# A change to a kernel

A Trainium2 kernel in raw Bass. Each change is traced through the code before it is run; then its result is given, and at the end why.

## The inputs

From the reference program:

~~~python
kernel_name = 'mk_decoder_preln_d1_seqx_r8_9d40ed'
~~~

The reference program's inputs, by name, type and shape:

~~~text
x: float32 [4, 512, 128]
ctx_1024: float32 [4, 77, 128]
L0_attn_w_norm_in: float32 [128]
L0_attn_conv_w: float32 [128, 4]
L0_attn_conv_b: float32 [128]
L0_attn_wq: float32 [128, 512]
L0_attn_wk: float32 [128, 512]
L0_attn_wv: float32 [128, 1024]
L0_attn_w_out: float32 [1024, 128]
L0_attn_w_spike: float32 [128, 512]
L0_attn_w_au: float32 [128, 64]
L0_attn_b_au: float32 [64]
L0_attn_w_ad: float32 [64, 512]
L0_attn_b_ad: float32 [512]
L0_attn_alpha_spike: float32 [1, 8, 64]
L0_attn_w_beta: float32 [128, 8]
L0_attn_b_beta: float32 [8]
L0_attn_beta_spike: float32 [1, 8, 64]
L0_attn_w_hn: float32 [8, 128]
L0_attn_w_u1: float32 [128, 64]
L0_attn_b_u1: float32 [64]
L0_attn_w_u2: float32 [64, 128]
L0_attn_b_u2: float32 [128]
L0_attn_w_ffn: float32 [128]
L0_attn_w_ff1: float32 [128, 512]
L0_attn_w_ff3: float32 [128, 512]
L0_attn_w_ff2: float32 [512, 128]
L0_xattn_Wq: float32 [128, 1024]
L0_xattn_bq: float32 [1024]
L0_xattn_Wk: float32 [128, 1024]
L0_xattn_bk: float32 [1024]
L0_xattn_Wv: float32 [128, 1024]
L0_xattn_bv: float32 [1024]
L0_xattn_Wo: float32 [1024, 128]
L0_xattn_bo: float32 [128]
L0_xattn_ln_gamma: float32 [128]
L0_xattn_ln_beta: float32 [128]
L0_ffn_k0: bool [256, 512]
L0_ffn_k1: bool [512, 512]
L0_ffn_k2: bool [512, 128]
L0_ffn_s0: float32 []
L0_ffn_s1: float32 []
L0_ffn_s2: float32 []
~~~

## The kernel

This version passes the check below. Parts that the changes do not touch are left out, as marked.

~~~python
from contextlib import ExitStack
import concourse.bass as bass
from concourse import mybir
P = 128
F32 = mybir.dt.float32
U32 = mybir.dt.uint32
U8 = mybir.dt.uint8
ACT = mybir.ActivationFunctionType
ALU = mybir.AluOpType
AX = mybir.AxisListType
VEC = {}
_at = 0
# ... lines 13 to 19 left out
def decoder_kernel(nc, x, ctx_in, vec_in, wq, wk, w_spike, wv, w_out, w_au, w_ad, w_beta, w_u1, w_u2,
                   w_ff1, w_ff3, w_ff2, Wq, Wk, Wv, Wo, k0, k1, k2, out):
    B, T, D = x.shape
    TOK = B * T
    NT = TOK // P
    DK, DV = 64, 128
    HP = wq.shape[1] // P
    C = 64
    NC = T // C
    LEVELS = 6
    R = w_au.shape[1]
# ... lines 31 to 33 left out
    S = ctx_in.shape[1]
# ... lines 35 to 37 left out
    with ctx:
# ... lines 39 to 43 left out
        bank = [banks[:, 512 * i:512 * i + 512] for i in range(8)]
# ... lines 45 to 49 left out
        hT = sb("hT", [P, TOK])
# ... lines 51 to 54 left out
        bdones = sb("bdones", [P, P])
# ... lines 56 to 61 left out
        def region(shape, of=work, cursor=used):
            n = 1
            for s in shape:
                n *= s
            flat = of[:, cursor[0]:cursor[0] + n]
            cursor[0] += n
            assert cursor[0] <= of.shape[1], cursor
            names = "abcd"[:len(shape)]
            if len(shape) == 1:
                return flat
            sizes = {c: s for c, s in zip(names[1:], shape[1:])}
            return flat.rearrange(f"p ({' '.join(names)}) -> p {' '.join(names)}", **sizes)
        def v(name, i=0, rows=P):
            return vec[0:rows, VEC[name][0] + i:VEC[name][0] + i + 1]
# ... lines 76 to 85 left out
        auT = auT_all[0:R]
        kept_end = used[0]
        wq_sb = region([HP, P])
        wk_sb = region([HP, P])
        wsp_sb = region([HP, P])
        wau_sb = region([R])
# ... lines 92 to 116 left out
        with nc.Block() as block:
# ... lines 118 to 131 left out
            def _(gp):
                for s in primed:
                    gp.sem_inc(s, 1)
# ... lines 135 to 138 left out
                gp.memset(bdones[:, :], 1.0).then_inc(consts, 1)
                gp.memset(mask[:, :, :], 0.0).then_inc(consts, 1)
                gp.wait_ge(consts, 6)
                gp.affine_select(out=ident[:, :], in_=ident[:, :], compare_op=ALU.not_equal, fill=1.0,
                                 base=0, pattern=[[-1, P]], channel_multiplier=1).then_inc(consts, 1)
                def keep_block(t, step, n, width, size, done):
                    gp.affine_select(out=t, in_=t, compare_op=ALU.is_ge, fill=0.0, base=0,
                                     pattern=[[-step, n], [0, width]], channel_multiplier=1).then_inc(consts, 1)
                    gp.wait_ge(consts, done + 1)
                    gp.affine_select(out=t, in_=t, compare_op=ALU.is_ge, fill=0.0, base=size - 1,
                                     pattern=[[step, n], [0, width]], channel_multiplier=-1).then_inc(consts, 1)
# ... lines 150 to 162 left out
                gp.memset(wad_sb[R:P], 0.0).then_inc(padded, 1)
                gp.wait_ge(padded, 1)
                gp.memset(auT_all[R:P], 0.0).then_inc(padded, 1)
            N_CONST = 9 + 3 * LEVELS
            @block.vector
            def _(ve):
                ve.wait_ge(x_loaded, 16)
                ve.tensor_reduce(mom[:, 0, :], xn, AX.X, ALU.add).then_inc(vn, 1)
                ve.wait_ge(vn, 1)
                ve.tensor_scalar(mom[:, 5, :], mom[:, 0, :], 1.0 / D, None, ALU.mult).then_inc(vn, 1)
# ... lines 173 to 176 left out
                ve.tensor_reduce(mom[:, 0, :], sqn, AX.X, ALU.add).then_inc(setup, 1)
                ve.wait_ge(setup, 1)
                ve.tensor_scalar(mom[:, 1, :], mom[:, 0, :], 1.0 / D, 1e-5, ALU.mult, ALU.add).then_inc(vn, 1)
                ve.wait_ge(pn, 1)
                ve.tensor_tensor(zn, zn, mom[:, 2, :].unsqueeze(2).broadcast_to([P, NT, D]),
                                 ALU.mult).then_inc(vn, 1)
                ve.wait_ge(vn, 5)
                ve.tensor_tensor(sqn, zn, zn, ALU.mult).then_inc(vn, 1)
                ve.wait_ge(vn, 6)
                ve.tensor_reduce(mom[:, 0, :], sqn, AX.X, ALU.add).then_inc(vn, 1)
                ve.wait_ge(vn, 7)
                ve.tensor_scalar(mom[:, 3, :], mom[:, 0, :], 1.0 / D, 1e-6, ALU.mult, ALU.add).then_inc(vn, 1)
                ve.wait_ge(pn, 2)
                ve.tensor_tensor(hn, zn, mom[:, 4, :].unsqueeze(2).broadcast_to([P, NT, D]),
                                 ALU.mult).then_inc(vn, 1)
                ve.wait_ge(tr_out, NT // 4)
                ve.wait_ge(w_loaded, 16 * 10)
                for b in range(B):
                    ve.tensor_scalar(conv[:, b], h0T[:, b, 0:T], v("conv_w", 0), v("conv_b"), ALU.mult, ALU.add)\
                        .then_inc(conv_ok, 1)
                for j in range(1, PAD + 1):
                    for b in range(B):
                        ve.wait_ge(conv_ok, B * (j - 1) + b + 1)
                        ve.scalar_tensor_tensor(conv[:, b], h0T[:, b, j:j + T], v("conv_w", j), conv[:, b],
                                                ALU.mult, ALU.add).then_inc(conv_ok, 1)
                for b in range(B):
                    ve.wait_ge(sig_ok, b + 1)
                    ve.tensor_tensor(hT[:, b * T:(b + 1) * T], conv[:, b], sig[:, b], ALU.mult).then_inc(h_ok, 1)
                ve.tensor_copy(wbeta_rep, wbeta_sb.rearrange("p (a b) -> p a b", b=2).unsqueeze(3)
                               .broadcast_to([P, HP, 2, DK])).then_inc(setup, 1)
                for hp in range(HP):
                    ve.tensor_scalar(bspike_bd[:, hp, :], bdones[:, :], v("beta_spike", hp), None, ALU.mult)\
                        .then_inc(setup, 1)
            @block.scalar
            def _(ac):
                ac.wait_ge(vn, 3)
                ac.activation(sqn, zn, ACT.Square).then_inc(an, 1)
                for n in range(NT // 4):
                    ac.wait_ge(tr_mm, n + 1)
                    ac.copy(zT[:, n * 512:(n + 1) * 512], bank[n][:, :])
                ac.wait_ge(w_loaded, 16 * 10)
                ac.wait_ge(consts, 2)
                for b in range(B):
                    ac.wait_ge(tr_mm, NT // 4 + b + 1)
                    ac.activation(h0T[:, b, PAD:], bank[4 + b][:, :], ACT.Copy, scale=v("w_norm")).then_inc(tr_out, 1)
                for b in range(B):
                    ac.wait_ge(conv_ok, B * PAD + b + 1)
                    ac.activation(sig[:, b], conv[:, b], ACT.Sigmoid).then_inc(sig_ok, 1)
            @block.tensor
            def _(pe):
                pe.wait_ge(consts, N_CONST)
                pe.wait_ge(x_loaded, 16)
                for k, (src, ready) in enumerate(((zn, 5), (hn, 9))):
                    pe.wait_ge(vn, ready)
                    for n in range(NT // 4):
                        for j in range(4):
                            last = pe.transpose(bank[4 * k + n][:, j * P:(j + 1) * P],
                                                src[:, 4 * n + j, :], ident[:, :])
# ... lines 235 to 246 stand in the diff
        SDS = 3
        sd_mm, sd_ok = sem("sd_mm"), sem("sd_ok")
        mconst = sem("mconst")
        au_mm, au_sg, au_ok = sem("au_mm"), sem("au_sg"), sem("au_ok")
        qk_mm, raw_ok, sq_ok = sem("qk_mm"), sem("raw_ok"), sem("sq_ok")
        ss_mm, nrm_ok, nrm_add, nrm_inv = sem("ss_mm"), sem("nrm_ok"), sem("nrm_add"), sem("nrm_inv")
        bc_mm, qk_ok = sem("bc_mm"), sem("qk_ok")
        charged, fired = sem("charged"), sem("fired")
        def qk_dst(j, tok):
            return (qT if j < HP else kT)[:, j % HP, tok]
        def tokens(b):
            return slice(b * T, b * T + T)
        def in_pair(t, k):
            return t.rearrange("p (b t) -> p b t", b=B)[:, :, k * PAIR:(k + 1) * PAIR]
        def charge(ve, t):
            ve.wait_ge(fired, t + 1)
            ve.scalar_tensor_tensor(mem[:, :, t], neg_mem, -0.9, mem[:, :, t], ALU.mult, ALU.add).then_inc(charged, 1)
        def fire(ve, t):
# ... lines 265 to 384 stand in the diff
        def spare_region(shape):
            return region(shape, spare, spare_at)
        W = C // 2
        beta_ring = spare_region([2, HP, TOK // NC])
        EA = spare_region([3, LEVELS + 1, HP, C])
        spk = spare_region([2, B * C])
        zal = spare_region([B * C])
        state = region([B, HP, DV])
        KS = region([2, HP, C])
        KQ = region([4, 2, HP, C])
        res = region([HP, DV])
        X = region([HP, C])
        XT = region([2, HP, C])
        Z = region([LEVELS - 1, HP, C])
        KSn = region([2, HP, C])
        U = region([HP, DV])
        On = region([HP, DV])
        al0 = region([B * C])
        be0 = region([B * C])
        decay = region([B, HP])
        tot_two = [[None] + [region([HP, C >> l]) for l in range(1, LEVELS)] for _ in range(2)]
        late_mask = region([LEVELS, W])
        eye = region([C])
# ... lines 408 to 413 left out
        diag_out, level_at = psL[:, :, 0:C], psL[:, :, C:2 * C]
        value_out, ksn_out = psR[:, :, 0:DV], psR[:, :, DV:DV + C]
# ... lines 416 to 450 left out
        head_rows = [slice(C * par, C * par + C) for par in range(2)]
# ... lines 452 to 459 left out
        x0_out = psZX[:, 0:HP * C].rearrange("p (a t) -> p a t", a=HP)
        crossed = [(par, 2 * ((par + swap) % 2) + s) for s in range(2) for swap in range(2) for par in range(2)]
        def from_head(par, hp):
            return head_rows[par], hp
        def to_time(par, hp):
            return head_rows[hp // 2], 2 * par + hp % 2
        class Round:
            def __init__(self, it):
                c = it // B
                self.it, self.b = it, it % B
                self.tok = slice(self.b * T + c * C, self.b * T + c * C + C)
                self.c = c
                self.two, self.three, self.four = it % 2, it % 3, it % 4
                self.chunk = slice(self.b * C, self.b * C + C)
        class Gate:
            def __init__(self, n):
                self.n, self.c, self.hp, self.two = n, n // HP, n % HP, n % 2
            def tokens(self, t):
                return t.rearrange("p (b t) -> p b t", b=B)[:, :, self.c * C:self.c * C + C]
        def by_chunk(t):
            return t.rearrange("p (b t) -> p b t", b=B)
        GATES = NC * HP
        QUARTER = C // HP
        def rounds(body):
            def at_round(i):
                return Round(i) if 0 <= i < ROUNDS else None
# ... lines 486 to 492 stand in the diff
        with nc.Block() as block:
            @block.gpsimd
            def _(gp):
                for t in (state, EA, Z):
                    gp.memset(t, 0.0).then_inc(zeroed, 1)
                gp.wait_ge(zeroed, 3)
                gp.wait_ge(folded, NFOLD)
                for slot in range(3):
                    gp.tensor_copy(EA[:, slot, 0], eye.unsqueeze(1).broadcast_to([P, HP, C])).then_inc(zeroed, 1)
# ... lines 502 to 505 left out
                def keys(n):
# ... lines 507 to 509 left out
                    gp.tensor_tensor(KS[:, n.two], kT[:, :, n.tok], beta_ring[:, n.c % 2, :, n.chunk], ALU.mult)\
                        .then_inc(keys_ok, 1)
                def products(n):
# ... lines 513 to 518 left out
                    gp.tensor_tensor(tot_of[1], a[:, :, :, 0], a[:, :, :, 1], ALU.mult).then_inc(tot_ok, 1)
                    for l in range(1, NTOT):
                        pairs = tot_of[l].rearrange("p a (j s) -> p a j s", s=2)
                        gp.wait_ge(tot_ok, n.it * NTOT + l)
                        gp.tensor_tensor(tot_of[l + 1], pairs[:, :, :, 0], pairs[:, :, :, 1], ALU.mult)\
# ... lines 524 to 527 left out
                    gp.tensor_tensor(decay[:, n.b, :], tot_of[NTOT][:, :, 0], tot_of[NTOT][:, :, 1],
                                     ALU.mult).then_inc(dec_ok, 1)
                def root(n):
                    gp.wait_ge(o_sq, n.it + 1)
                    gp.tensor_tensor(ms[:, 0, :], ms[:, 0, :], ms[:, 3, :], ALU.add).then_inc(ms_ok, 1)
                    gp.wait_ge(ms_ok, n.it + 1)
                    gp.tensor_tensor(ms[:, 1, :], ms[:, 0, :], ms[:, 2, :], ALU.pow).then_inc(rr_ok, 1)
                def body(prev, cur, nxt, aft, aft2, gate, gate_old, scan):
                    if prev:
                        root(prev)
# ... lines 538 to 542 left out
            def _(ve):
                for l in range(LEVELS):
                    halves = mask[:, l, :].rearrange("p (x j s t) -> p x j s t", x=2, s=2, t=1 << l)[:, :, :, 1, :]
                    ve.tensor_tensor(late_mask[:, l].rearrange("p (j t) -> p j t", t=1 << l), halves[:, 0], halves[:, 1],
                                     ALU.add).then_inc(folded, 1)
                ve.tensor_tensor(eye, ident[:, 0:C], ident[:, C:2 * C], ALU.add).then_inc(folded, 1)
# ... lines 549 to 555 left out
                def scale_query(n):
                    ve.tensor_tensor(KQ[:, n.four, 1], qT[:, :, n.tok], aT[:, :, n.tok], ALU.mult).then_inc(kq_ok, 1)
                def prefix(n, l):
# ... lines 559 to 569 left out
                    ve.tensor_tensor(second, second, by, ALU.mult).then_inc(kq_ok, 1)
                def suffix(n, l):
# ... lines 572 to 580 left out
                    ve.tensor_tensor(first, first, by, ALU.mult).then_inc(ks_ok, 1)
# ... lines 582 to 595 left out
                def add_x(n, l):
                    ve.wait_ge(x_mm, n.it * NX + l)
                    at_ = first_half(X, l)
                    ve.tensor_tensor(at_, at_, packed(psZX, l), ALU.add).then_inc(x_ok, 1)
                def add_xt(n, l):
                    ve.wait_ge(xt_mm, n.it * NINV + l)
                    at_ = second_half(XT[:, n.two], l)
                    ve.tensor_tensor(at_, at_, packed(psXT, l), ALU.add).then_inc(xt_ok, 1)
                def update(n, half):
                    ve.wait_ge(s_dec, n.it + 1)
                    ve.wait_ge(s_mm, n.it + 1)
                    heads = slice(2 * half, 2 * half + 2)
                    ve.tensor_tensor(state[:, n.b, heads, :], state[:, n.b, heads, :], value_out[:, heads], ALU.add)\
                        .then_inc(s_ok, 1)
                def spikes(g):
                    ve.wait_ge(fired, (g.c + 1) * C + 1)
                    if g.n >= 2:
                        ve.wait_ge(beta_mm, g.n - 1)
                    ve.tensor_scalar(by_chunk(spk[:, g.two]), g.tokens(aT[:, g.hp]), 1.0, None, ALU.is_gt)\
                        .then_inc(spk_ok, 1)
                def drive(g):
# ... lines 617 to 620 left out
                    ve.scalar_tensor_tensor(zal, spk[:, g.two], v("alpha_spike", g.hp), psG[:, 0:B * C],
                                            ALU.mult, ALU.add).then_inc(zal_ok, 1)
                def alpha(g):
                    ve.wait_ge(al0_ok, g.n + 1)
                    ve.scalar_tensor_tensor(g.tokens(aT[:, g.hp]), by_chunk(psG[:, B * C:2 * B * C]), 0.0, by_chunk(al0),
                                            ALU.is_equal, ALU.max).then_inc(alpha_ok, 1)
                def beta(g):
# ... lines 628 to 630 left out
                    ve.scalar_tensor_tensor(beta_ring[:, g.c % 2, g.hp], psG[:, B * C:2 * B * C], 0.0, be0,
                                            ALU.is_gt, ALU.mult).then_inc(beta_ok, 1)
                def spike(t, h):
                    if t is not None and h % 2 == 0:
                        charge(ve, t + h // 2)
                    if t is not None and h % 2 == 1:
                        fire(ve, t + h // 2)
                def body(prev, cur, nxt, aft, aft2, gate, gate_old, scan):
                    for l in range(1, NINV + 1):
                        h = 6 * (l - 1)
                        spike(scan, h)
# ... lines 642 to 650 stand in the diff
                        if aft:
                            suffix(aft, l)
                        spike(scan, h + 3)
                        if aft:
                            keep(aft, l)
                        spike(scan, h + 4)
                        if nxt:
                            add_xt(nxt, l)
                        spike(scan, h + 5)
                        if l == 1 and gate:
                            spikes(gate)
                        if l == 2 and gate_old:
                            beta(gate_old)
                        if l == 3 and aft2:
                            scale_key(aft2)
                        if l == 4 and gate:
                            drive(gate)
# ... lines 668 to 673 stand in the diff
                        prefix(aft2, 0)
                        suffix(aft2, 0)
                    spike(scan, 6 * NINV + 1)
                    if aft2:
                        diagonal(aft2)
                        keep(aft2, 0)
                rounds(body)
            @block.tensor
            def _(pe):
                def level(n, l):
# ... lines 684 to 693 left out
                    if l == 0:
                        for head in crossed:
                            (rows, hp), (to, a) = from_head(*head), to_time(*head)
                            pe.matmul(diag_out[to, a], KS[rows, n.two, hp], qT[rows, hp, n.tok],
                                      start=True, stop=True)
                    late = KQ[:, n.four].rearrange("p x a (j s t) -> p a x j s t", s=2, t=1 << l)[:, :, :, :, 1, :]
                    for head in crossed:
                        (rows, hp), (to, a) = from_head(*head), to_time(*head)
                        last = pe.matmul(level_out(l)[to, a], KS[rows, n.two, hp], late[rows, hp],
                                         start=True, stop=True)
                    last.then_inc(lvl_mm, 1)
                def turn_start(n):
                    pe.wait_ge(x_init, n.it + 1)
                    pe.wait_ge(x_ok, n.it * NX)
                    for hp in range(HP):
                        for rows in head_rows:
                            last = pe.matmul(x0_out[rows, hp], XT[rows, n.two, hp], eye[rows], start=True, stop=True)
                    last.then_inc(x0_mm, 1)
                def turn_ks(n):
# ... lines 713 to 716 left out
                    for head in crossed:
                        (rows, hp), (to, a) = from_head(*head), to_time(*head)
                        last = pe.matmul(ksn_out[to, a], KS[rows, n.two, hp], eye[rows], start=True, stop=True)
# ... lines 720 to 749 left out
                def values(n):
                    pe.wait_ge(s_ok, n.it * 2)
                    pe.wait_ge(ksn_ok, min(n.it + 2, ROUNDS))
                    for par in range(2):
                        for half, to in enumerate(head_rows):
                            pe.matmul(value_out[to, 2 * par:2 * par + 2], hT[:, n.tok],
                                      wv_sb[:, 2 * half:2 * half + 2, par, :], start=True, stop=False,
                                      skip_group_check=True)
# ... lines 758 to 772 left out
                def read_state(n, swap):
                    pe.wait_ge(kq_ok, (n.it + 1) * NKQ)
                    if swap:
                        pe.wait_ge(o_half, n.it + 1)
                    elif n.it:
                        pe.wait_ge(yout_ok, n.it * 2)
                    for s in range(2):
                        for par in range(2):
                            hp = 2 * ((par + swap) % 2) + s
                            (rows, hp), (to, a) = from_head(par, hp), to_time(par, hp)
                            last = pe.matmul(o_out[to, a], KQ[rows, n.four, 1, hp], state[rows, n.b, hp, :],
                                             start=s == 0 and not swap, stop=False, skip_group_check=True)
                    last.then_inc(o_old if swap else o_half, 1)
                def spike_sums(g):
# ... lines 787 to 789 left out
                    pe.matmul(psG[:, 0:B * C], wad_sb[:, g.hp, :], g.tokens(auT_all), start=True, stop=True)
                    pe.matmul(psG[:, B * C:2 * B * C], bdones[:, :], spk[:, g.two], start=True, stop=True)\
                        .then_inc(ab_mm, 1)
                def beta_sums(g):
                    pe.wait_ge(alpha_ok, g.n + 1)
                    pe.matmul(psG[:, 0:B * C], wbeta_rep[:, g.hp].rearrange("p a b -> p (a b)"), g.tokens(hT[:, :]),
                              start=True, stop=False, skip_group_check=True)
                    pe.matmul(psG[:, 0:B * C], bspike_bd[:, g.hp, :], spk[:, g.two],
                              start=False, stop=True, skip_group_check=True).then_inc(beta_mm, 1)
                def read_chunk(n):
# ... lines 800 to 802 left out
                    for hp in range(HP):
                        for rows in head_rows:
                            last = pe.matmul(o_out[rows, hp], EA[rows, n.three, LEVELS, hp], U[rows, hp, :],
                                             start=False, stop=True, skip_group_check=True)
                    last.then_inc(o_mm, 1)
                def write_state(n):
                    pe.wait_ge(ksn_ok, n.it + 1)
                    pe.wait_ge(u_ok, n.it + 1)
                    for head in crossed:
                        (to, hp), (rows, a) = from_head(*head), to_time(*head)
                        last = pe.matmul(value_out[to, hp], KSn[rows, n.two, a], U[rows, a, :],
# ... lines 814 to 820 left out
                def body(prev, cur, nxt, aft, aft2, gate, gate_old, scan):
                    for l in range(1, NINV + 1):
                        if nxt:
                            make_z(nxt, l)
                        if l == 1 and gate_old:
                            beta_sums(gate_old)
                        if l == 2 and nxt:
                            turn_ks(nxt)
                        if cur:
                            if l == 3:
                                values(cur)
# ... lines 832 to 838 stand in the diff
                            level(aft, l)
                        if nxt:
                            make_xt(nxt, l)
                        if l == 3 and cur:
                            correct(cur)
                        if l == 3 and prev:
# ... lines 845 to 856 stand in the diff
                rounds(body)
            @block.scalar
            def _(ac):
                def copy_z(n, l):
                    ac.wait_ge(z_mm, n.it * NINV + l)
                    ac.copy(first_half(Z[:, l - 1], l), packed(psZX, l)).then_inc(z_ok, 1)
                def start_xt(n):
                    if n.it == 0:
                        ac.wait_ge(zeroed, NZERO)
                    ac.wait_ge(e_ok, n.it * LEVELS + 1)
                    if n.it >= 2:
                        ac.wait_ge(u_mm, n.it - 1)
                    ac.copy(XT[:, n.two], EA[:, n.three, 0]).then_inc(x_init, 1)
                def copy_start(n):
                    ac.wait_ge(x0_mm, n.it + 1)
                    ac.copy(X, x0_out).then_inc(x0_ok, 1)
                def keep_ks(n):
                    ac.wait_ge(ksn_mm, n.it + 1)
                    ac.copy(KSn[:, n.two], ksn_out).then_inc(ksn_ok, 1)
                def fade(n):
                    ac.wait_ge(dec_ok, n.it + 1)
                    ac.wait_ge(o_old, n.it + 1)
                    for hp in range(HP):
                        last = ac.activation(state[:, n.b, hp, :], state[:, n.b, hp, :], ACT.Copy,
                                             scale=decay[:, n.b, hp:hp + 1])
                    last.then_inc(s_dec, 1)
                def keep_res(n):
                    ac.wait_ge(res_mm, n.it + 1)
                    ac.copy(res, value_out).then_inc(res_ok, 1)
                def keep_u(n):
                    ac.wait_ge(u_mm, n.it + 1)
                    ac.copy(U, value_out).then_inc(u_ok, 1)
                def square(n, a):
# ... lines 890 to 894 left out
                    done = ac.activation(On[:, a, :], o_out[:, a], ACT.Square, scale=DV ** -0.5,
# ... lines 896 to 898 left out
                def normalise(n):
                    ac.wait_ge(rr_ok, n.it + 1)
                    for a in range(HP):
                        last = ac.activation(On[:, a, :], o_out[:, a], ACT.Copy, scale=ms[:, 1, a:a + 1])
                    last.then_inc(on_ok, 1)
                def soft_alpha(g):
# ... lines 905 to 907 left out
                    ac.activation(al0, zal, ACT.Sigmoid, bias=v("b_ad", g.hp)).then_inc(al0_ok, 1)
                def soft_beta(g):
# ... lines 910 to 912 left out
                    ac.activation(be0, psG[:, 0:B * C], ACT.Sigmoid, bias=v("b_beta", g.hp)).then_inc(be0_ok, 1)
                def keep_out(n):
                    ac.wait_ge(yout_mm, n.it + 1)
                    for par, dst in enumerate((qT, kT)):
                        ac.copy(dst[:, :, n.tok].rearrange("p (x s) t -> p s x t", s=2),
                                turned[:, 2 * par:2 * par + 2].rearrange("p s (x t) -> p s x t", x=2))\
                            .then_inc(yout_ok, 1)
                def body(prev, cur, nxt, aft, aft2, gate, gate_old, scan):
                    for l in range(1, NINV + 1):
# ... lines 922 to 925 left out
                        if l == 1 and prev:
                            square(prev, 0)
                            square(prev, 1)
                        if l == 2 and nxt:
                            keep_ks(nxt)
                        if l == 2 and prev:
                            square(prev, 2)
                            square(prev, 3)
                        if l == 3 and prev:
                            normalise(prev)
                        if l == 3 and cur:
# ... lines 937 to 952 stand in the diff
        def late_region(shape):
            return region(shape, late, late_at)
        wff1_sb = late_region([FT * P])
        wff3_sb = late_region([FT * P])
        wff2_sb = late_region([FT, D])
        Wq_sb = late_region([XP, P])
        Wk_sb = late_region([XP, P])
# ... lines 960 to 969 left out
        NTB = T // P
        Q2 = late_region([XP, T])
# ... lines 972 to 977 left out
        VB = region([XH * DK])[0:S]
        PR = region([2, XH, S])
        PT = region([XH, P])[0:S]
        FH = hT[:, :].rearrange("p (f t) -> p f t", f=FT)
        smx = region([2, 3, XH])
        m = [region([T]) for _ in range(7)]
        H1 = Q2[:, 0:F2]
        H2 = Q2[:, F2:2 * F2]
        u1_gate, u1_act = FH[0:R, 0], FH[0:R, 1]
        x_nat = region([T // P, D])
# ... lines 988 to 1015 left out
        with nc.Block() as block:
# ... lines 1017 to 1041 left out
            def _(gp):
                gp.memset(KB, 0.0).then_inc(kb_zero, 1)
                gp.wait_ge(tw, TW_SIGN)
                gp.tensor_scalar(w0_sb, k0_sb, 2.0, -1.0, ALU.mult, ALU.add).then_inc(signs, 1)
                gp.tensor_scalar(w1_sb, k1_sb, 2.0, -1.0, ALU.mult, ALU.add).then_inc(signs, 1)
                gp.tensor_scalar(w2_sb, k2_sb, 2.0, -1.0, ALU.mult, ALU.add).then_inc(signs, 1)
                gp.wait_ge(signs, 3)
                gp.tensor_tensor(w0_sb[:, 0], w0_sb[:, 0], w0_sb[:, 1], ALU.subtract).then_inc(signs, 1)
                gp.tensor_scalar(s0x2, v("s0"), 2.0, None, ALU.mult).then_inc(signs, 1)
                gp.tensor_scalar(s1x2, v("s1"), 2.0, None, ALU.mult).then_inc(signs, 1)
                gp.tensor_tensor(centre_w, ident[:, :], mean_w[:, :], ALU.subtract).then_inc(signs, 1)
                def root(b, k):
                    gp.wait_ge(n_eps, b * NORMS + k + 1)
                    gp.tensor_tensor(stat[:, 1], stat[:, 0], half[:, 0:NTB], ALU.pow).then_inc(n_rs, 1)
# ... lines 1056 to 1067 left out
            def _(pe):
# ... lines 1069 to 1088 left out
                def front_u1(tok):
                    pe.matmul(bank[1][0:R, :], wu1_sb[:, :], zT[:, tok], start=True, stop=True).then_inc(u1_mm, 1)
# ... lines 1091 to 1104 left out
                with pe.Fori(0, B) as b:
# ... lines 1106 to 1117 left out
                    for f in range(FT):
                        pe.wait_ge(ff_ok, b * FT + f + 1)
                        pe.matmul(bank[0][:, :], wff2_sb[:, f, :], FH[:, f, :], start=f == 0, stop=False,
                                  skip_group_check=True)
# ... lines 1122 to 1158 left out
                    for n in range(NTB):
# ... lines 1160 to 1175 left out
                        for h in range(XH):
                            a, par = h // 2, h % 2
# ... lines 1178 to 1221 left out
            def _(ac):
                ac.wait_ge(ctx_mm, 1)
                ac.copy(ctxT, bank[0][:, 0:B * S].rearrange("p (b s) -> p b s", b=B)).then_inc(ctx_ok, 1)
                def square(src):
                    ac.activation(m[1], src, ACT.Square).then_inc(n_sq, 1)
                def front_sig(row):
                    ac.wait_ge(u1_mm, row + 1)
                    ac.activation(u1_gate, bank[1][0:R, :], ACT.Sigmoid, bias=v("b_u1", 0, R)).then_inc(u1_sig, 1)
                def front_gate(row):
                    ac.wait_ge(u2_mm, row + 1)
                    ac.activation(m[2], bank[1][:, :], ACT.Sigmoid, bias=v("b_u2")).then_inc(gate_ok, 1)
# ... lines 1233 to 1239 left out
                with ac.Fori(0, B) as b:
                    for f in range(FT):
# ... lines 1242 to 1246 left out
                        ac.activation(m[5 + f % 2], bank[4 + 2 * (f % 2)][:, :], ACT.Sigmoid).then_inc(ff_sig, 1)
                    ac.wait_ge(n_cen, b * CEN + 1)
                    square(bank[2][:, :])
                    ac.copy(m[0], bank[2][:, :]).then_inc(cen_out, 1)
                    ac.wait_ge(kb_mm, b + 1)
                    for j in range(2):
                        for par in range(2):
                            rows = slice(DK * par, DK * par + DK)
                            for a in range(4):
                                last = ac.activation(KB[rows, 4 * j + a, par, :],
                                                     bank[j][rows, a * S:(a + 1) * S], ACT.Identity,
                                                     bias=vec[rows, VEC["bk"][0] + 4 * j + a:VEC["bk"][0] + 4 * j + a + 1])
                            last.then_inc(kb_ok, 1)
                    ac.copy(cb, ctxT[:, bass.ds(b, 1), :].squeeze(1)).then_inc(cb_ok, 1)
                    for a in range(XP):
                        ac.wait_ge(q2_mm, b * XP + a + 1)
                        ac.activation(Q2[:, a, :], bank[4 + a % 4][:, :], ACT.Identity, bias=v("bq", a)).then_inc(q2_ok, 1)
                    ac.wait_ge(vb_mm, b + 1)
                    for j in range(2):
                        ac.copy(VB[:, j * 512:(j + 1) * 512], bank[2 + j][0:S, :]).then_inc(vb_ok, 1)
                    def exponent(n):
                        ac.wait_ge(sub_ok, at((b * NTB + n) * 3 + 3))
                        ac.activation(PR[:, n % 2], PR[:, n % 2], ACT.Exp, scale=DK ** -0.5).then_inc(exp_ok, 1)
# ... lines 1270 to 1279 left out
                    for n in range(NTB):
                        ac.wait_ge(pv_mm, at(b * NTB + n + 1))
                        for j in range(2):
                            for a in range(4):
                                last = ac.activation(XO[:, 4 * j + a, n * P:(n + 1) * P],
                                                     (bank[3], bank[7])[j][:, a * P:(a + 1) * P], ACT.Identity,
                                                     bias=v("bv", 4 * j + a))
# ... lines 1287 to 1295 left out
                    ac.copy(m[0], bank[2][:, :]).then_inc(cen_out, 1)
# ... lines 1297 to 1299 left out
                    ac.copy(m[0], bank[2][:, :]).then_inc(cen_out, 1)
                    front_gate(b + 1)
                    for f in range(F2):
                        ac.wait_ge(h1_mm, b * F2 + f + 1)
                        ac.activation(H1[:, f, :], bank[4 + f][:, :], ACT.Relu, scale=s0x2).then_inc(h1_ok, 1)
                    for f in range(F2):
                        ac.wait_ge(h2_mm, b * F2 + f + 1)
                        ac.activation(H2[:, f, :], bank[f][:, :], ACT.Relu, scale=s1x2).then_inc(h2_ok, 1)
# ... lines 1308 to 1310 left out
                    ac.copy(m[6], bank[5][:, :]).then_inc(row_done, 1)
            @block.vector
            def _(ve):
                def factors(b, k):
                    ve.wait_ge(n_mm, b * NORMS + k + 1)
                    ve.tensor_scalar(stat[:, 0], bank[3][:, 0:NTB], EPS[k], None, ALU.add).then_inc(n_eps, 1)
# ... lines 1317 to 1323 left out
                def front_act(row):
                    ve.wait_ge(u1_sig, row + 1)
                    ve.scalar_tensor_tensor(u1_act, bank[1][0:R, :], v("b_u1", 0, R), u1_gate,
                                            ALU.add, ALU.mult).then_inc(u1_ok, 1)
                def front_gated(row):
                    ve.wait_ge(gate_ok, row + 1)
                    ve.wait_ge(at_mm, row + 1)
                    ve.tensor_tensor(m[2], m[2], bank[0][:, :], ALU.mult).then_inc(gated, 1)
                def front_y1(row, tok):
                    ve.wait_ge(gated, row + 1)
                    ve.tensor_tensor(m[3], m[2], zT[:, tok], ALU.add).then_inc(y1_ok, 1)
# ... lines 1335 to 1337 left out
                with ve.Fori(0, B) as b:
                    factors(b, 0)
                    ve.scalar_tensor_tensor(m[4], m[3], v("w_ffn"), bank[3][:, :], ALU.mult, ALU.mult).then_inc(n_out, 1)
                    for f in range(FT):
                        g = m[5 + f % 2]
                        ve.wait_ge(ff_sig, b * FT + f + 1)
                        ve.tensor_tensor(g, g, bank[4 + 2 * (f % 2)][:, :], ALU.mult).then_inc(ff_mul, 1)
                        ve.wait_ge(ff_mul, b * FT + f + 1)
                        ve.tensor_tensor(FH[:, f, :], g, bank[5 + 2 * (f % 2)][:, :], ALU.mult).then_inc(ff_ok, 1)
                    ve.wait_ge(ff2_mm, b + 1)
                    ve.tensor_tensor(m[4], m[3], bank[0][:, :], ALU.add).then_inc(x1_ok, 1)
                    factors(b, 1)
                    ve.tensor_tensor(m[3], m[0], bank[3][:, :], ALU.mult).then_inc(n_out, 1)
# ... lines 1351 to 1362 left out
                    def inverse_sum(n):
                        i = b * NTB + n
                        ve.wait_ge(exp_ok, i + 1)
                        ve.tensor_reduce(smx[:, n % 2, 1, :], PR[:, n % 2], AX.X, ALU.add).then_inc(sum_ok, 1)
                        ve.wait_ge(sum_ok, i + 1)
                        ve.reciprocal(smx[:, n % 2, 2, :], smx[:, n % 2, 1, :]).then_inc(inv_ok, 1)
# ... lines 1369 to 1384 left out
                    ve.scalar_tensor_tensor(m[5], bank[0][:, :], v("bo"), m[3], ALU.add, ALU.add).then_inc(wo_ok, 1)
# ... lines 1386 to 1389 left out
                    ve.scalar_tensor_tensor(m[4], m[3], v("ln_beta"), m[4], ALU.add, ALU.add).then_inc(x2_ok, 1)
                    front_act(b + 1)
                    factors(b, 3)
                    ve.tensor_tensor(m[3], m[0], bank[3][:, :], ALU.mult).then_inc(n_out, 1)
# ... lines 1394 to 1397 left out
                    ve.scalar_tensor_tensor(m[5], bank[4][:, :], v("s2"), m[4], ALU.mult, ALU.add).then_inc(y_ok, 1)
_OUT = "out_dram"
def pack_vectors(a, np):
    rows = {
# ... lines 1402 to 1416 left out
    for name, (at, n) in VEC.items():
# ... lines 1418 to 1440 left out
~~~

## The check

Each version is built for the chip and then run in the instruction-level simulator with its race detector on. The run must end, and the outputs must be finite and agree with the reference within bounds. A version can fail by a data race, a semaphore race, a deadlock, NaN or inf, wrong values, a read of memory that it has not written, or a refusal by the build. The simulator fills memory that was never written with NaN and refuses most reads of bytes that still belong to an earlier tile.

## Change 1, to the kernel above

~~~diff
--- before.py
+++ after.py
@@ -235,12 +235,14 @@
                         last.then_inc(tr_mm, 1)
         used[0] = early_end
         NQK = 2 * HP
-        sq_buf = region([2, T])
-        nrm = region([T])[0:2 * NQK]
-        nrm_e = region([T])[0:2 * NQK]
-        au_sig = region([T])[0:R]
-        pick = region([NQK, 2 * NQK])
-        spread = region([NQK, P])[0:2 * NQK]
+        GROUPS = 4
+        ROWS = P // GROUPS
+        sq_buf = region([NQK, T])
+        nrm = region([T])
+        nrm_e = region([T])
+        au_sig = region([2, T])[0:R]
+        pick = region([2, ROWS])
+        spread = region([2, P])
         neg_mem = mom[:, 4, 0:HP * B]
         mem = aT.rearrange("p a (b t) -> p (a b) t", b=B)
         PAIR = T // B
@@ -265,120 +267,144 @@
             ve.wait_ge(charged, t + 1)
             ve.scalar_tensor_tensor(neg_mem, mem[:, :, t], 1.0, mem[:, :, t], ALU.is_gt, ALU.subtract)\
                 .then_inc(fired, 1)
+        group_rows = [slice(ROWS * g, ROWS * g + ROWS) for g in range(GROUPS)]
         with nc.Block() as block:
             @block.vector
             def _(ve):
                 ve.memset(neg_mem, 0.0).then_inc(fired, 1)
                 ve.wait_ge(sd_ok, HP)
-                def scale_group(b, j):
-                    n = b * NQK + j
-                    ve.wait_ge(bc_mm, n + 1)
-                    ve.wait_ge(raw_ok, n + 1)
-                    ve.tensor_tensor(qk_dst(j, tokens(b)), qk_dst(j, tokens(b)), bank[5 + j % 2][:, :], ALU.mult)\
+                def keep_au(b):
+                    ve.wait_ge(au_sg, b + 1)
+                    ve.scalar_tensor_tensor(auT[:, tokens(b)], bank[b][0:R, :], v("b_au", 0, R), au_sig[:, b % 2],
+                                            ALU.add, ALU.mult).then_inc(au_ok, 1)
+                def invert(b):
+                    ve.wait_ge(nrm_ok, b + 1)
+                    if b:
+                        ve.wait_ge(bc_mm, 2 * b)
+                    ve.tensor_scalar(nrm_e, nrm, 1e-6, None, ALU.add).then_inc(nrm_add, 1)
+                    ve.wait_ge(nrm_add, b + 1)
+                    ve.reciprocal(nrm_e, nrm_e).then_inc(nrm_inv, 1)
+                def scale(b, j):
+                    ve.wait_ge(bc_mm, 2 * b + j // GROUPS + 1)
+                    ve.wait_ge(raw_ok, b * NQK + j + 1)
+                    ve.tensor_tensor(qk_dst(j, tokens(b)), qk_dst(j, tokens(b)), bank[4 + j % GROUPS][:, :], ALU.mult)\
                         .then_inc(qk_ok, 1)
                 for b in range(B + 1):
                     for j in range(NQK):
                         if b < B:
-                            for t in range(4 * (b * NQK + j), 4 * (b * NQK + j) + 4):
+                            for t in range(2 * (b * NQK + j), 2 * (b * NQK + j) + 2):
                                 charge(ve, t)
                                 fire(ve, t)
-                        if b < B and j == 2:
-                            ve.wait_ge(au_sg, b + 1)
-                            ve.scalar_tensor_tensor(auT[:, tokens(b)], bank[7][0:R, :], v("b_au", 0, R), au_sig,
-                                                    ALU.add, ALU.mult).then_inc(au_ok, 1)
-                        if b:
-                            scale_group(b - 1, j)
-                    if b < B:
-                        ve.wait_ge(nrm_ok, b + 1)
-                        if b:
-                            ve.wait_ge(bc_mm, b * NQK)
-                        ve.tensor_scalar(nrm_e, nrm, 1e-6, None, ALU.add).then_inc(nrm_add, 1)
-                        ve.wait_ge(nrm_add, b + 1)
-                        ve.reciprocal(nrm_e, nrm_e).then_inc(nrm_inv, 1)
+                        if b == 0 and j < B:
+                            keep_au(j)
+                        if b and j == 1:
+                            invert(b - 1)
+                        if b and j in (3, 4):
+                            scale(b - 1, 2 * (j - 3))
+                            scale(b - 1, 2 * (j - 3) + 1)
+                        if b and j in (6, 7):
+                            scale(b - 1, 2 * (j - 4))
+                            scale(b - 1, 2 * (j - 4) + 1)
             @block.tensor
             def _(pe):
                 for hp in range(HP):
-                    pe.matmul(bank[hp][:, :], wsp_sb[:, hp, :], in_pair(hT[:, :], 0), start=True, stop=True)\
+                    pe.matmul(bank[4 + hp][:, :], wsp_sb[:, hp, :], in_pair(hT[:, :], 0), start=True, stop=True)\
                         .then_inc(sd_mm, 1)
-                pe.wait_ge(mconst, 6)
-                def add_squares(b, j):
-                    pe.wait_ge(sq_ok, b * NQK + j + 1)
-                    if b and j == 0:
-                        pe.wait_ge(nrm_ok, b)
-                    pe.matmul(bank[4][0:2 * NQK, :], pick[:, j, :], sq_buf[:, j % 2, :],
-                              start=j == 0, stop=j == NQK - 1).then_inc(ss_mm, 1)
-                def spread_norm(b, j):
+                for b in range(B):
+                    pe.matmul(bank[b][0:R, :], wau_sb[:, :], hT[:, tokens(b)], start=True, stop=True).then_inc(au_mm, 1)
+                def project(b, j):
                     n = b * NQK + j
+                    if n < 2:
+                        pe.wait_ge(au_ok, n + 1)
+                    else:
+                        pe.wait_ge(sq_ok, n - 1)
+                    pe.matmul(bank[j % 2][:, :], (wq_sb if j < HP else wk_sb)[:, j % HP, :], hT[:, tokens(b)],
+                              start=True, stop=True).then_inc(qk_mm, 1)
+                def drive_later(s):
+                    if s:
+                        pe.wait_ge(sd_ok, HP + s)
+                    else:
+                        pe.wait_ge(au_ok, 3)
+                    pe.matmul(bank[2][:, :], wsp_sb[:, s % HP, :], in_pair(hT[:, :], 1 + s // HP),
+                              start=True, stop=True).then_inc(sd_mm, 1)
+                def sum_squares(b, h):
+                    pe.wait_ge(sq_ok, b * NQK + GROUPS * h + GROUPS)
+                    if h == 0:
+                        if b:
+                            pe.wait_ge(nrm_ok, b)
+                        else:
+                            pe.wait_ge(au_ok, B)
+                            pe.wait_ge(mconst, 10)
+                    for g, rows in enumerate(group_rows):
+                        last = pe.matmul(bank[3][rows, :], pick[:, h, :], sq_buf[:, GROUPS * h + g, :],
+                                         start=h == 0, stop=h == 1, skip_group_check=True)
+                    last.then_inc(ss_mm, 1)
+                def spread_norm(b, h):
                     pe.wait_ge(nrm_inv, b + 1)
-                    if n >= 2:
-                        pe.wait_ge(qk_ok, n - 1)
-                    pe.matmul(bank[5 + j % 2][:, :], spread[:, j, :], nrm_e, start=True, stop=True).then_inc(bc_mm, 1)
+                    pe.wait_ge(sd_ok, HP)
+                    pe.wait_ge(qk_ok, b * NQK + GROUPS * h)
+                    for g, rows in enumerate(group_rows):
+                        last = pe.matmul(bank[4 + g][:, :], spread[rows, h, :], nrm_e[rows, :], start=True, stop=True)
+                    last.then_inc(bc_mm, 1)
                 for b in range(B + 1):
-                    if b < B:
-                        if b:
-                            pe.wait_ge(au_ok, b)
-                        pe.matmul(bank[7][0:R, :], wau_sb[:, :], hT[:, tokens(b)], start=True, stop=True)\
-                            .then_inc(au_mm, 1)
                     for j in range(NQK):
                         if b < B:
-                            if j < 4:
-                                pe.wait_ge(sd_ok, HP + b * SDS - (SDS - min(j + 1, SDS) if b else 0))
-                            if b * NQK + j >= 4:
-                                pe.wait_ge(sq_ok, b * NQK + j - 3)
-                            pe.matmul(bank[j % 4][:, :], (wq_sb if j < HP else wk_sb)[:, j % HP, :], hT[:, tokens(b)],
-                                      start=True, stop=True).then_inc(qk_mm, 1)
-                            if j >= 1:
-                                add_squares(b, j - 1)
-                        if b:
-                            spread_norm(b - 1, j)
-                    if b < B:
-                        for s in range(SDS):
-                            n = b * SDS + s
-                            pe.wait_ge(sq_ok, b * NQK + 5 + s)
-                            pe.matmul(bank[s][:, :], wsp_sb[:, n % HP, :], in_pair(hT[:, :], 1 + n // HP),
-                                      start=True, stop=True).then_inc(sd_mm, 1)
-                        add_squares(b, NQK - 1)
+                            project(b, j)
+                            if j in (1, 3, 5):
+                                drive_later(b * SDS + j // 2)
+                        if b and j == 0:
+                            sum_squares(b - 1, 1)
+                        if b and j == 2:
+                            spread_norm(b - 1, 0)
+                        if b < B and j == 4:
+                            sum_squares(b, 0)
+                        if b and j == 5:
+                            spread_norm(b - 1, 1)
             @block.scalar
             def _(ac):
                 def keep_drive(n, k, hp, ps):
                     ac.wait_ge(sd_mm, n + 1)
                     ac.mul(in_pair(aT[:, hp], k), ps.rearrange("p (b t) -> p b t", b=B), 2.0).then_inc(sd_ok, 1)
+                def root(b):
+                    ac.wait_ge(ss_mm, 2 * b + 2)
+                    if b:
+                        ac.wait_ge(nrm_add, b)
+                    ac.activation(nrm, bank[3][:, :], ACT.Sqrt).then_inc(nrm_ok, 1)
                 for hp in range(HP):
-                    keep_drive(hp, 0, hp, bank[hp])
+                    keep_drive(hp, 0, hp, bank[4 + hp])
                 for b in range(B):
                     ac.wait_ge(au_mm, b + 1)
-                    if b:
-                        ac.wait_ge(au_ok, b)
-                    ac.activation(au_sig, bank[7][0:R, :], ACT.Sigmoid, bias=v("b_au", 0, R)).then_inc(au_sg, 1)
+                    if b >= 2:
+                        ac.wait_ge(au_ok, b - 1)
+                    ac.activation(au_sig[:, b % 2], bank[b][0:R, :], ACT.Sigmoid, bias=v("b_au", 0, R)).then_inc(au_sg, 1)
+                for b in range(B):
                     for j in range(NQK):
                         n = b * NQK + j
                         ac.wait_ge(qk_mm, n + 1)
-                        ac.copy(qk_dst(j, tokens(b)), bank[j % 4][:, :]).then_inc(raw_ok, 1)
-                        if n >= 2:
-                            ac.wait_ge(ss_mm, n - 1)
-                        ac.activation(sq_buf[:, j % 2, :], bank[j % 4][:, :], ACT.Square).then_inc(sq_ok, 1)
-                    for s in range(SDS):
-                        n = b * SDS + s
-                        keep_drive(HP + n, 1 + n // HP, n % HP, bank[s])
-                    ac.wait_ge(ss_mm, (b + 1) * NQK)
-                    if b:
-                        ac.wait_ge(nrm_inv, b)
-                    ac.activation(nrm, bank[4][0:2 * NQK, :], ACT.Sqrt).then_inc(nrm_ok, 1)
+                        ac.copy(qk_dst(j, tokens(b)), bank[j % 2][:, :]).then_inc(raw_ok, 1)
+                        if b:
+                            ac.wait_ge(ss_mm, 2 * (b - 1) + j // GROUPS + 1)
+                        ac.activation(sq_buf[:, j, :], bank[j % 2][:, :], ACT.Square).then_inc(sq_ok, 1)
+                        if j in (1, 3, 5):
+                            s = b * SDS + j // 2
+                            keep_drive(HP + s, 1 + s // HP, s % HP, bank[2])
+                        if b and j == 1:
+                            root(b - 1)
+                root(B - 1)
             @block.gpsimd
             def _(gp):
                 gp.memset(pick, 0.0).then_inc(mconst, 1)
                 gp.memset(spread, 1.0).then_inc(mconst, 1)
                 gp.wait_ge(mconst, 2)
-                sp_v = spread.rearrange("r j (x d) -> r (j x) d", x=2)
-                gp.affine_select(out=sp_v, in_=sp_v, compare_op=ALU.is_equal, fill=0.0, base=0,
-                                 pattern=[[-1, 2 * NQK], [0, DK]], channel_multiplier=1).then_inc(mconst, 1)
-                for par in range(2):
-                    gp.wait_ge(mconst, 3 + par)
-                    for j in range(NQK):
-                        last = gp.tensor_copy(pick[:, j, 2 * j + par:2 * j + par + 1], bdones[:, C * par:C * par + 1])
-                    last.then_inc(mconst, 1)
-                gp.wait_ge(mconst, 5)
-                gp.sem_inc(mconst, 1)
+                for rows in group_rows:
+                    sp_v = spread[rows].rearrange("r h (x d) -> r (h x) d", x=2)
+                    gp.affine_select(out=sp_v, in_=sp_v, compare_op=ALU.is_equal, fill=0.0, base=0,
+                                     pattern=[[-1, 4], [0, DK]], channel_multiplier=1).then_inc(mconst, 1)
+                gp.wait_ge(mconst, 6)
+                for h in range(2):
+                    for par in range(2):
+                        gp.tensor_copy(pick[:, h, 2 * h + par:2 * h + par + 1], bdones[:, C * par:C * par + 1])\
+                            .then_inc(mconst, 1)
         used[0] = kept_end
         spare = gates[:, :, :, :].rearrange("p g a t -> p (g a t)")
         spare_at = [HP * TOK]
@@ -486,7 +512,7 @@
             def at_gate(i):
                 return Gate(i) if 0 <= i < GATES else None
             def at_scan(i):
-                return i * QUARTER if 2 * HP <= i < GATES else None
+                return i * QUARTER if HP <= i < GATES else None
             for i in range(-7, ROUNDS + 1):
                 body(*[at_round(i + k) for k in (-1, 0, 1, 2, 3)], at_gate(i + 7), at_gate(i + 6),
                      at_scan(i + 11))
@@ -642,9 +668,6 @@
                         if nxt and l < NINV:
                             add_x(nxt, l)
                         spike(scan, h + 1)
-                        if l == 1 and prev:
-                            update(prev, 0)
-                            update(prev, 1)
                         if aft:
                             prefix(aft, l)
                         spike(scan, h + 2)
@@ -668,6 +691,9 @@
                         if l == 4 and aft2:
                             scale_query(aft2)
                     spike(scan, 6 * NINV)
+                    if cur:
+                        update(cur, 0)
+                        update(cur, 1)
                     if gate:
                         alpha(gate)
                     if aft2:
@@ -832,7 +858,9 @@
                             if l == 4:
                                 solve(cur)
                             if l == 5:
+                                read_state(cur, 0)
                                 write_state(cur)
+                                read_state(cur, 1)
                         if nxt and l < NINV:
                             make_x(nxt, l)
                         if aft:
@@ -845,12 +873,9 @@
                             turn_out(prev)
                         if l == 3 and gate:
                             spike_sums(gate)
-                    if cur:
-                        read_state(cur, 0)
                     if aft:
                         turn_start(aft)
                     if cur:
-                        read_state(cur, 1)
                         read_chunk(cur)
                     if aft2:
                         level(aft2, 0)
@@ -937,16 +962,16 @@
                             keep_res(cur)
                         if l == 4 and cur:
                             keep_u(cur)
+                        if l == 4 and aft:
+                            start_xt(aft)
                         if l == 4 and prev:
                             keep_out(prev)
+                        if l == 5 and cur:
+                            fade(cur)
                         if l == 5 and gate:
                             soft_alpha(gate)
-                        if l == 5 and aft:
-                            start_xt(aft)
                     if aft:
                         copy_start(aft)
-                    if cur:
-                        fade(cur)
                 rounds(body)
         late = gates[:, :, :, :].rearrange("p g a t -> p (g a t)")
         late_at, used[0] = [0], 0
~~~

### Trace

1. Hunks in order.
   - Regions: `sq_buf` to [8,512], `nrm`/`nrm_e` to 128 rows, `au_sig` two slots, `pick` [2,32], `spread` [2,128].
   - Normalisation block: drives in banks 4-7, `au` in banks 0-3, projections in banks 0/1, later drives in bank 2, squares in bank 3, spread norms in banks 4-7; 2 scan steps per slot instead of 4; `mconst` target 10.
   - `at_scan` starts at `HP`, not `2 * HP`.
   - Vector `update(prev)` at l=1 becomes `update(cur)` after l=5.
   - Tensor `read_state` moves to l=5 around `write_state`.
   - Scalar `start_xt` moves l=5 to l=4; `fade` moves into l=5.

2. Sizes. Banks hold 512 columns, so T=512; `bank[4 + b]` and the layout give B=4, HP=4, NQK=8, NC=8 and GATES=32. Old regions total 1024+1536+128+1024 = 3712 floats; the new ones 4096+512+512+1024+64+256 = 6464. Does `work` hold this? `early_end` and the width of `work` are left out. The phase-2 regions printed from `kept_end` reach about 9,200 floats before the `tot_two` and mask regions, while wq, wk, wsp plus 6464 come to about 8,000 plus R. The exact total cannot be formed, but nothing points to an overflow.

3. Constants. `pick` and `spread` memsets give `mconst` 2, four `affine_select`s give 6, four copies give 10; PE waits for 10 before the first `sum_squares`. In group g, `spread` keeps row 2h+x for columns 64x to 64x+63, provided the channel index counts from the operand's first partition. The Trainium skill does not say how that index counts for an operand starting at partition 32. `pick[:, h, 2h+par]` sends projection 4h+g to the same row, so both sides match. Rows 4-31 of each group are 0, become 1e6 after add and reciprocal, and meet zero rows of `spread`: finite, contribution 0.

4. Operand legality. `bank[3][rows, :]` takes 32 columns of `pick` at start partitions 0/32/64/96; `spread[rows, h, :]` and `nrm_e[rows, :]` start there too. The Trainium skill's TensorE page allows those starts. Row tiles write separate banks 4+g, so different row tiles never write one bank. The bank-3 column tiles share one row span; `start` at h=0 clears only the written quadrants, as the PSUM page states for trn2, so the four groups are independent and h=1 accumulates.

5. First trips. Scalar drains banks 4-7 (`sd_ok` 4), then computes the four sigmoids. Slot reuse at b=2 waits `au_ok` 1, supplied by `keep_au(0)`. That call waits `au_sg` 1 only, so no cycle. PE `project(0,0)` waits `au_ok` 1 for bank 0, `project(0,1)` waits 2, `drive_later(0)` waits 3 for bank 2, and `sum_squares(0,0)` waits 4 for bank 3. For n>=2, `sq_ok` n-1 means the square of n-2 is finished in that bank, and its earlier copy is ahead of it in ScalarE's strict FIFO.

6. Middle trip, b=1. PE j=0: project, then `sum_squares(0,1)` waits `sq_ok` 8 and leaves `ss_mm` 2. Scalar square j=0 waits `ss_mm` 1, j=4 waits 2: both are the reader of that `sq_buf` slot. After j=1, `root(0)` waits `ss_mm` 2 and gives `nrm_ok` 1. Vector `invert(0)` gives `nrm_inv` 1. PE at j=2 waits for it after issuing `project(1,2)`, so Scalar is not starved. At j=4 `sum_squares(1,0)` waits `nrm_ok` 1, protecting bank 3 from `root`.

7. Scales: Vector j=3,4 handle 0-3 on `bc_mm` 1; PE j=5 waits `qk_ok` 4; Vector j=6,7 handle 4-7 on `bc_mm` 2. `invert(1)` waits `bc_mm` 2 before overwriting `nrm_e`; `root(1)` waits `nrm_add` 1 before `nrm`. Last trip b=4: `sum_squares(3,1)`, the trailing `root(B - 1)`, `invert(3)`, `spread_norm(3,*)` and the scales all have partners; `qk_ok` ends at 32.

8. Later drives: s runs 0-11, pairs 1-3; `drive_later(s)` waits `sd_ok` 4+s, which is the drain of s-1 from bank 2. The scan touches only t<64, inside pair 0, while Scalar writes pairs 1-3, so those bytes are disjoint.

9. Scan count. Phase 1 now leaves `fired` at 65. Gate 0 at i=-7 needs (0+1)*64+1 = 65. `at_scan(4)` at i=-7 starts at t=64, and 16 steps a round bring `fired` to 129 by the end of i=-4; gate 4 at i=-3 needs 129. In general 16*(i+11) equals 64*(c+1) at i=4c-7, exactly enough. No step is skipped or repeated.

10. Does early `read_state(cur, 0)` overwrite `o_out` or `turned` too soon? It waits `yout_ok` 2n, produced by `keep_out(prev)` on Scalar at l=4. That needs `turn_out(prev)`, on PE at l=3, after `normalise`. So it precedes l=5 without a cycle. State for the same b was updated at n-4; `values(n)` at l=3 already waited `s_ok` 2n. `read_state(cur, 1)` waits `o_half`, separating the two row-tile sets in one bank. `read_chunk` has left-out waits but still follows in PE order.

11. `write_state` between them writes `value_out`, not `o_out`. The levels and `make_xt` now also fall between `read_state` and `read_chunk`; could their `start=True` clear `o_out` bits? Bank assignments of `psXT` and `level_out` are left out, and no printed line places them in that bank. `turn_start` already stood between the two in the passing order.

12. `fade(cur)` waits `dec_ok` and `o_old` n+1; PE reaches `o_old` without anything Scalar does after `fade`, since `u_ok` and `yout_ok` come at l=4. Readers of the old state, `correct` and both reads, are ahead of `o_old`. `update(cur)` waits `s_dec` and `s_mm`; `alpha(gate)` behind it needs `soft_alpha`, which follows `fade`. No ring closes. The update of round 31 still runs, at i=31, and `value_out` is not written again until `values(n+1)` sees `s_ok`.

13. `start_xt(aft)` at l=4 overwrites XT slot (n+2)%2, the slot of cur. It waits `u_mm` n+1, the end of `solve(cur)` at l=4, and `e_ok` 6(n+2)+1 comes from `keep(aft2, 0)` one round earlier. Ordered and reachable.

14. Forecast: no fault met on the printed lines. The riskiest new access is the `read_state` write into `o_out` at l=5, closed by `pe.wait_ge(yout_ok, n.it * 2)`. What remains is the region total, hidden bank sharing, and the partition base of `affine_select`. A pass is expected.

Verdict before the run: it passes the check (chance of passing: 81 in 100).

### Result

The version passed the check. It also gave the right result on a Trainium2 chip.

## Why change 1 passed

A near version failed with a data race:

~~~text
RaceCondition: Serialization hazard (Pool instruction with Q7 core 0 reading SBUF partitions 32-47 then Pool instruction with Q7 core 2 reading SBUF partitions 32-47): the earlier instruction is Pool instruction #40 and engine Pool is only synchronized with Pool instructions through #38 when the current instruction issues; two Q7 cores both reading, or both writing, the same 16 SBUF partitions at the same time can corrupt data and hang the Pool engine (seen on trn2 hardware). Make the Pool engine wait for the earlier instruction's completion before it issues the current one.
Earlier instruction:
[cut]
~~~

From that version to this one:

~~~diff
--- before.py
+++ after.py
@@ -401,4 +401,5 @@
                     gp.affine_select(out=sp_v, in_=sp_v, compare_op=ALU.is_equal, fill=0.0, base=0,
                                      pattern=[[-1, 4], [0, DK]], channel_multiplier=1).then_inc(mconst, 1)
+                gp.wait_ge(mconst, 6)
                 for h in range(2):
                     for par in range(2):
~~~

The place where it could most easily have broken is the Pool setup of `pick` and `spread`. Each `affine_select` on `spread[rows]` covers 32 partitions. Q7 cores count from the operand's start partition, so for rows 32-63 core 0 handles 32-47. The following `tensor_copy` starts at partition 0 and spans 128 partitions, so there core 2 handles 32-47, reading `bdones`.

The rule comes from the message: two cores must not both read, or both write, the same 16 partitions at once. The GPSIMD skill page adds that consecutive Pool instructions are no barrier between cores. Bytes need not overlap; `spread` and `bdones` are different buffers.

In this version `gp.wait_ge(mconst, 6)` holds the first copy until two memsets and four selects have completed. The near version differs only by lacking that line. Its message says Pool was synchronized only through #38 when the later instruction issued. Likely #40 is the select on rows 32-63 and the later one is the first copy; the visible text names no source line.

The other changes of core map are covered: `gp.wait_ge(mconst, 2)` orders the 128-partition memsets before the selects. The four selects touch disjoint partitions, and the copies all start at 0, so each partition keeps its core.

The trace in hindsight. The forecast was right, but no step closed the risk that broke the near version. Step 3 counts "four `affine_select`s give 6, four copies give 10" and asks only about PE's wait for 10; it never tests Pool against itself, nor quotes `gp.wait_ge(mconst, 6)`. Step 14 names the `read_state` write as riskiest instead.

Recounted: 3712 and 6464 floats, 65 and 129 for `fired`, 32 for `qk_ok`.

Step 2 (width of `work`), step 10 (placement of `turned`) and step 11 (bank sharing) leaned on left-out lines. Step 3 left the channel base open. The build settles the space doubt; the correct chip result supports the channel base counting from the operand's start. The simulator pass found no bank fault on its run.

To carry over. When a change makes Pool work on operands starting at partitions 32, 64 or 96 next to Pool work starting at 0, map each Q7 core from each operand's start and look for a completion wait or a drain between instructions that have different cores both reading, or both writing, the same 16 partitions, even in different buffers.
